# State-space mixer block and gated feed-forward block, each with layer normalization

A Trainium2 kernel in raw Bass, and a series of changes to it. Each change is traced through the code, then its result is given.

The first phase walks tiles of 512 rows, each in four chunks of 128, through projections, a four-tap convolution, a chunked state-space scan, a gated output and a squared-ReLU MLP. The tensor engine writes numbered items into PSUM banks, two for the scalar engine and three for the vector engine; order tables give each name its number, and counts such as s_ai, s_ad, s_di and s_dd announce items filled and drained. Many operands are split into a high and a low part, and beside this work low_bits and low_sum test the feed-forward weights for low bits. The second phase runs a gated layer and two Gelu layers over the stored rows, with four banks for the scalar engine, two for the vector engine and two accumulators in acc. Most orderings between engines are semaphore counts computed from the tile index.

## The inputs

The reference program's inputs, by name, type and shape:

~~~text
L0_attn_x: float32 [2, 2048, 256]
L0_attn_w_in: float32 [256, 1288]
L0_attn_conv_w: float32 [768, 4]
L0_attn_conv_b: float32 [768]
L0_attn_dt_bias: float32 [8]
L0_attn_a_log: float32 [8]
L0_attn_d_skip: float32 [8]
L0_attn_norm_w: float32 [512]
L0_attn_w_out: float32 [512, 256]
L0_attn_w_fc: float32 [256, 1024]
L0_attn_w_proj: float32 [1024, 256]
L0_ffn_w1_w: float32 [1024, 256]
L0_ffn_w1_s: float32 [1024]
L0_ffn_w2_w: float32 [1024, 256]
L0_ffn_w2_s: float32 [1024]
L0_ffn_h1_w: float32 [1024, 1024]
L0_ffn_h1_s: float32 [1024]
L0_ffn_h2_w: float32 [1024, 1024]
L0_ffn_h2_s: float32 [1024]
L0_ffn_w3_w: float32 [256, 1024]
L0_ffn_w3_s: float32 [256]
~~~

## The kernel

This version passes the check below. Parts that the changes do not touch are left out, as marked.

~~~python
from contextlib import ExitStack
import concourse.bass as bass
from concourse import mybir
F32 = mybir.dt.float32
F32R = mybir.dt.float32r
I32 = mybir.dt.int32
ALU = mybir.AluOpType
ACT = mybir.ActivationFunctionType
AX = mybir.AxisListType
P = 128
TILE = 512
CH = TILE // P
D = 256
KD = D // P
INNER = 512
KI = INNER // P
HEADS = 8
HDIM = INNER // HEADS
CONV = INNER + 2 * P
MC = CONV // P
TAPS = 4
HALO = TAPS - 1
PROJ = 2 * INNER + 2 * P + HEADS
HID = 4 * D
KH = HID // P
EPS_OUT = 1.1920929e-07
EPS_GATE = 1e-05
EPS_LN = 1e-05
LOW_BITS = 0xFFF
CONV_ORDER = (4, 5, 0, 1, 2, 3)
F_ACT = ["dt"] + [f"xbc{m}" for m in CONV_ORDER] + [f"z{c}" for c in range(CH)]
C_ACT = ["cums"] + [f"{n}{c}" for c in range(CH) for n in ("xt", "dlo", "dhi")]
M_ACT = [f"fc{j}" for j in range(KH)]
FM_ACT = F_ACT[:7] + [n for c in range(CH) for n in (f"fc{c}", f"z{c}")] + M_ACT[CH:]
C_DVE = ["gb0"]
# ... lines 36 to 38 left out
F_DVE = ["xnT0", "xnT1"]
TURN_XN = CH - 2
_at = C_DVE.index(f"wo{TURN_XN - 1}") + 1
CF_DVE = C_DVE[:_at] + F_DVE + C_DVE[_at:]
M_DVE = [f"yT{CH - 1}", f"wo{CH - 1}", "hT0", "hT1"]
FIRST = (F_ACT, F_DVE, F_DVE)
HI = lambda order: [n for n in order if "T" in n]
LOOP = (C_ACT + FM_ACT, CF_DVE + M_DVE, HI(CF_DVE + M_DVE))
LAST = (C_ACT + M_ACT, C_DVE + M_DVE, HI(C_DVE + M_DVE))
ACT_BANKS, DVE_BANKS = 2, 3
assert len(LOOP[0]) % ACT_BANKS == 0 and len(LOOP[1]) % DVE_BANKS == 0
B_ACT_BANKS, B_DVE_BANKS = 4, 2
NBA, NBD = 3 * KH, KD + KH
FFN_COLS = {"w1": (0, KD, HID), "w2": (KD * HID, KD, HID), "h1": (2 * KD * HID, KH, HID),
            "h2": ((2 * KD + KH) * HID, KH, HID), "w3": ((2 * KD + 2 * KH) * HID, KH, D)}
FFN_WORDS = (2 * KD + 2 * KH) * HID + KH * D
CHECKS = 4
# ... lines 56 to 60 left out
    def act(self, name):
        return self.base[0] + self.orders[0].index(name)
# ... lines 63 to 73 left out
def post_ln_block(nc, x, w_in, conv_w, conv_b, dt_bias, a_log, d_skip, norm_w, w_out, w_fc, w_proj,
                  w_ffn, s1, s2, sh1, sh2, s3, out, seq_len):
    N = x.shape[0]
    TILES = N // TILE
    SEQ_TILES = seq_len // TILE
    PIECE = FFN_WORDS // TILES
    LOW = PIECE // CHECKS
    assert PIECE * TILES == FFN_WORDS and LOW * CHECKS == PIECE and KH * D <= PIECE
    ctx = ExitStack()
    with ctx:
        def sb(name, shape, dt=F32, into=ctx):
            return into.enter_context(nc.sbuf_tensor(name, shape, dt))
        def sem(name):
            return ctx.enter_context(nc.semaphore(name))
# ... lines 88 to 111 left out
        STAT_STEPS = CH + 6
        rows = lambda ap, at: (ap.rearrange("n f -> (n f)")[bass.ds(at, TILE * D)]
                               .rearrange("(c p f) -> p c f", p=P, f=D))
        banks = [ctx.enter_context(nc.psum_tensor(f"bank{i}", [P, 512], F32)) for i in range(8)]
        raw = nc.dram_tensor("ffn_raw", (P, FFN_WORDS), F32, kind="Internal").ap()
        x1_dram = nc.dram_tensor("x1_rows", (N, D), F32, kind="Internal").ap()
# ... lines 118 to 128 left out
        A = lambda name, shape, dt=F32: sb(name, shape, dt, a_ctx)
# ... lines 130 to 153 left out
        RA = A("RA", [P, 2, HEADS, P])
        E = A("E", [P, 2, HEADS, P])
        Gm, Bt = A("Gm", [P, 2, P]), A("Bt", [P, 2, P])
        xt, u, ud, y = (A(n, [P, 2, INNER]) for n in ("xt", "u", "ud", "y"))
        S = A("S", [P, 2, INNER])
# ... lines 159 to 216 left out
        def m_split(eng, i, j):
            if j < CH:
                eng.wait_ge(s_ml, CH * i + j + 1)
            else:
                eng.wait_ge(s_mld, (KH - CH) * i + j - CH + 1)
        MASKS = 12
        with nc.Block() as block:
# ... lines 224 to 264 left out
            def _(pe):
                def three(o, hi, lo, rhi, rlo, first, last):
                    pe.matmul(o, lo, rhi, start=first, stop=False, skip_group_check=True)
                    pe.matmul(o, hi, rlo, start=False, stop=False, skip_group_check=True)
# ... lines 269 to 275 left out
                def dve_drained(w, name):
                    pe.wait_ge(s_dd, w.dve(name) + 1 + DVE_BANKS)
                def turn_xn(w, t):
                    pe.wait_ge(s_xn, CH * t + CH)
                    for k in range(KD):
                        b = dve_item(w, f"xnT{k}")
                        for c in range(CH):
                            last = pe.transpose(b[:, c * P:(c + 1) * P], xn[:, c, k * P:(k + 1) * P], ident[:])
                        last.then_inc(s_di, 1)
                def xbc(w, m):
                    b = act_item(w, f"xbc{m}")
                    cols = slice(INNER + m * P, INNER + (m + 1) * P)
                    for k in range(KD):
                        last = three(b[:], w_in_hi[:, k, cols], w_in_lo[:, k, cols],
                                     xnT_hi[:, k, :], xnT_lo[:, k, :], k == 0, k == KD - 1)
                    last.then_inc(s_ai, 1)
                def dt_rows(w):
# ... lines 293 to 298 left out
                    last.then_inc(s_ai, 1)
                def turn_dt(w, t):
                    pe.wait_ge(s_ad, w.act("dt") + 1 + ACT_BANKS)
                    pe.wait_ge(s_sup, CH * t + 1)
# ... lines 303 to 318 left out
                def pre(w, i, c):
                    tok = slice(c * P, (c + 1) * P)
                    b = act_item(w, f"xt{c}")
                    pe.wait_ge(s_xc, MC * i + MC)
                    for m in range(KI):
                        last = pe.transpose(b[:, m * P:(m + 1) * P], xc[:, m, tok], ident[:])
                    last.then_inc(s_ai, 1)
                    b = dve_item(w, f"gb{c}")
                    pe.transpose(b[:, P:2 * P], xc[:, KI, tok], ident[:])
                    pe.matmul(b[:, 0:P], xc[:, KI, tok], xc[:, KI + 1, tok], start=True, stop=True,
                              skip_group_check=True).then_inc(s_di, 1)
                    for half, name in enumerate(("dlo", "dhi")):
                        b = act_item(w, f"{name}{c}")
                        pe.wait_ge(s_ra, CH * i + c + 1)
                        src = RA[:, c % 2, half * 4:half * 4 + 4, :].rearrange("p h l -> p (h l)")
                        pe.matmul(b[:], tri_gt[:], src, start=True, stop=True).then_inc(s_ai, 1)
                def main(w, i, c):
                    tok = slice(c * P, (c + 1) * P)
                    b = dve_item(w, f"yoff{c}")
                    pe.wait_ge(s_sdec, CH * i + c + 1)
                    pe.matmul(b[:], xc[:, KI + 1, tok], S[:, c % 2, :], start=True, stop=True).then_inc(s_di, 1)
                    b = dve_item(w, f"ydiag{c}")
                    pe.wait_ge(s_M, CH * i + c + 1)
                    pe.wait_ge(s_u, 3 * (CH * i + c) + 2)
                    for n in range(HEADS):
                        hs = slice(n * HDIM, (n + 1) * HDIM)
                        last = pe.matmul(b[:, hs], E[:, c % 2, n, :], u[:, c % 2, hs], start=True, stop=True)
                    last.then_inc(s_di, 1)
                    pe.wait_ge(s_sup, CH * i + c + 1)
                    pe.matmul(st_bank[:], Bt[:, c % 2, :], ud[:, c % 2, :], start=True, stop=True).then_inc(s_si, 1)
                def turn_y(w, i, c):
                    b = dve_item(w, f"yT{c}")
                    pe.wait_ge(s_y, CH * i + c + 1)
                    for k in range(KI):
                        last = pe.transpose(b[:, k * P:(k + 1) * P], y[:, c % 2, k * P:(k + 1) * P], ident[:])
                    last.then_inc(s_di, 1)
                def out_rows(w, i, c):
                    b = dve_item(w, f"wo{c}")
                    dve_drained(w, f"yT{c}")
                    for k in range(KI):
                        last = three(b[:, 0:D], yT_hi[:, k, :], yT_lo[:, k, :],
                                     w_out_hi[:, k, :], w_out_lo[:, k, :], k == 0, k == KI - 1)
                    last.then_inc(s_di, 1)
# ... lines 362 to 368 left out
                def fc(w, i, j):
                    b = act_item(w, f"fc{j}")
                    if j == 0:
                        dve_drained(w, "hT1")
                    cols = slice(j * P, (j + 1) * P)
                    for k in range(KD):
                        last = three(b[:], w_fc_hi[:, k, cols], w_fc_lo[:, k, cols],
                                     hT_hi[:, k, :], hT_lo[:, k, :], k == 0, k == KD - 1)
                    last.then_inc(s_ai, 1)
                def proj(w, i, j):
                    m_split(pe, i, j)
                    if j == 0:
                        pe.wait_ge(s_pjd, CH * i + 1)
                    for c in range(CH):
                        tok = slice(c * P, (c + 1) * P)
                        o = pj_banks[c // 2][:, (c % 2) * D:(c % 2 + 1) * D]
                        last = three(o, m_hi[:, j % 2, tok], m_lo[:, j % 2, tok], w_pj_hi[:, j, :],
                                     w_pj_lo[:, j, :], j == 0 and c % 2 == 0, j == KH - 1)
                    last.then_inc(s_pj, 1)
                def iteration(w, i, more):
                    sums_of_a(w, i)
                    pre(w, i, 0)
                    for c in range(CH):
                        if c < CH - 1:
                            pre(w, i, c + 1)
                        if c > 0:
                            turn_y(w, i, c - 1)
                        main(w, i, c)
                        if c > 0:
                            out_rows(w, i, c - 1)
                        if more and c == TURN_XN:
                            turn_xn(w, i + 1)
                    if more:
                        dt_rows(w)
                        xbc(w, 4)
                    turn_y(w, i, CH - 1)
                    if more:
                        turn_dt(w, i + 1)
                        xbc(w, 5)
                    out_rows(w, i, CH - 1)
                    if more:
                        xbc(w, 0)
                    if more:
                        xbc(w, 1)
                    turn_h(w, i)
                    if more:
                        xbc(w, 2)
                        xbc(w, 3)
                    for j in range(KH):
                        fc(w, i, j)
                        if j > 0:
# ... lines 420 to 423 left out
                w = Where(FIRST, 0)
                pe.wait_ge(s_masks, MASKS)
                turn_xn(w, 0)
                pe.wait_ge(s_wlo, 1)
# ... lines 428 to 439 left out
            def _(act):
                LOG_EXP = "natural_log_exp_and_others"
                act.sem_inc(s_ad, ACT_BANKS)
                X_STEPS, DT_STEPS = CH + 1, 2
                C_STEPS = 2 * CH + CH + 1
                def item(w, name):
                    act.wait_ge(s_ai, w.act(name) + 1)
                    return banks[w.act_bank(name)]
# ... lines 448 to 450 left out
                def x_rms(step, t):
# ... lines 452 to 456 left out
                    nc.scalar.activation(rsx, lnx, ACT.Exp, scale=-0.5).then_inc(s_rsx, 1)
                def xnT(w):
                    for k in range(KD):
                        hi_part(w, f"xnT{k}", xnT_hi[:, k, :])
                def xbc(w, t, m):
                    b = item(w, f"xbc{m}")
                    if m == CONV_ORDER[0]:
                        ge(act, s_halo, t)
                    nc.scalar.activation(xp[:, m, HALO:], b[:], ACT.Copy).then_inc(s_ad, 1)
                def dt_copy(w):
                    b = item(w, "dt")
                    nc.scalar.activation(dtT[0:HEADS, :], b[0:HEADS, :], ACT.Copy).then_inc(s_ad, 1)
                def softplus(step, t):
                    act.wait_ge(s_dtv, t + 1)
                    step.link(nc.scalar.activation(ab_dt, v_dt, ACT.Abs))
                    step.link(nc.scalar.activation(e_dt, ab_dt, ACT.Exp, scale=-1.0))
                    nc.scalar.activation(ln_dt, e_dt, ACT.Ln, bias=eps[:, 2:3]).then_inc(s_dtl, 1)
# ... lines 474 to 483 left out
                def pre(w, i, c):
                    b = item(w, f"xt{c}")
                    if c >= 2:
                        act.wait_ge(s_u, 3 * (CH * i + c - 1))
                    nc.scalar.activation(xt[:, c % 2, :], b[:], ACT.Copy).then_inc(s_ad, 1)
                    for half, name in enumerate(("dlo", "dhi")):
                        b = item(w, f"{name}{c}")
                        if c >= 2:
                            act.wait_ge(s_di, w.dve(f"ydiag{c - 2}") + 1)
                        dst = E[:, c % 2, half * 4:half * 4 + 4, :].rearrange("p h l -> p (h l)")
                        nc.scalar.activation(dst, b[:], ACT.Exp).then_inc(s_ad, 1)
                def gate_rms(step, w, i, c):
                    act.wait_ge(s_y, CH * i + c + 1)
                    step.link(nc.scalar.activation(junk[:], y[:, c % 2, :], ACT.Square,
                                                   accum_out=ssy[:, c:c + 1]))
                    step.link(nc.scalar.activation(lny[:, c:c + 1], ssy[:, c:c + 1], ACT.Ln,
                                                   scale=1.0 / INNER, bias=eps[:, 1:2]))
                    nc.scalar.activation(rsy[:, c:c + 1], lny[:, c:c + 1], ACT.Exp, scale=-0.5).then_inc(s_rsy, 1)
                def yT(w, c):
                    hi_part(w, f"yT{c}", flat3(yT_hi))
                def low_sum(i, n):
                    act.wait_ge(s_low, CHECKS * i + n + 1)
                    nc.scalar.activation(low[:].bitcast(F32), low[:], ACT.Copy,
                                         accum_out=lowsum[:, bass.ds(CHECKS * i + n, 1)]).then_inc(s_sum, 1)
# ... lines 508 to 511 left out
                    act.wait_ge(s_dd, w.dve(f"wo{CH - 1}") + 1 + DVE_BANKS)
                    for c in range(CH):
                        step.link(nc.scalar.activation(junk[:, 0:D], h[:, c, :], ACT.Square,
                                                       accum_out=ssh[:, c:c + 1]))
                    step.link(nc.scalar.activation(lnh, ssh, ACT.Ln, scale=1.0 / D, bias=eps[:, 0:1]))
                    nc.scalar.activation(r2h, lnh, ACT.Exp, scale=-1.0).then_inc(s_r2h, 1)
                def fc(w, i, j):
                    b = item(w, f"fc{j}")
                    if j >= 2:
                        m_split(act, i, j - 2)
                    m = m_fc[:, j % 2, :]
                    nc.scalar.activation(m, b[:], ACT.Relu).then_inc(s_ad, 1)
                    act.wait_ge(s_ad, w.act(f"fc{j}") + 1 + ACT_BANKS)
                    nc.scalar.activation(m, m, ACT.Square).then_inc(s_m, 1)
                    if j >= 2:
                        act.wait_ge(s_pj, KH * i + j - 1)
                    act.wait_ge(s_m, KH * i + j + 1)
                    nc.scalar.activation(m_hi[:, j % 2, :], m, ACT.Copy).then_inc(s_mh, 1)
                def iteration(w, i, more):
                    per = C_STEPS + X_STEPS + DT_STEPS
                    step = Steps(act, s_as, X_STEPS + DT_STEPS + per * i)
                    act.preload_act_table_set(LOG_EXP)
                    b = item(w, "cums")
                    nc.scalar.activation(dec[:].rearrange("p n c -> p (n c)"), b[:, 0:3 * CH * HEADS],
                                         ACT.Exp).then_inc(s_ad, 1)
                    pre(w, i, 0)
                    for c in range(CH):
                        if c < CH - 1:
                            pre(w, i, c + 1)
                        if c > 0:
                            yT(w, c - 1)
                            gate_rms(step, w, i, c - 1)
                        low_sum(i, c)
                        if more and c == 1:
                            x_rms(step, i + 1)
                        if more and c == TURN_XN:
                            xnT(w)
                    if more:
                        dt_copy(w)
                        xbc(w, i + 1, 4)
                    yT(w, CH - 1)
                    gate_rms(step, w, i, CH - 1)
                    if more:
                        xbc(w, i + 1, 5)
                        xbc(w, i + 1, 0)
                        xbc(w, i + 1, 1)
                        softplus(step, i + 1)
                    hT(w)
                    if more:
                        xbc(w, i + 1, 2)
                        xbc(w, i + 1, 3)
                    h_rms(step, w)
                    for j in range(KH):
# ... lines 565 to 573 left out
                act.preload_act_table_set(LOG_EXP)
                act.wait_ge(s_masks, MASKS)
                x_rms(step, 0)
                act.wait_ge(s_stage[0], 16)
# ... lines 578 to 599 left out
                    iteration(Where(LOOP, i), i, True)
                iteration(Where(LAST, TILES - 1), TILES - 1, False)
            @block.gpsimd
            def _(pool):
                pool.memset(ident[:], 0.0).then_inc(s_masks, 1)
                pool.memset(ones[:], 1.0).then_inc(s_masks, 1)
                for n, v in enumerate((EPS_OUT, EPS_GATE, 1.0, -0.5)):
                    pool.memset(eps[:, n:n + 1], v).then_inc(s_masks, 1)
                pool.memset(S[:, 0, :], 0.0).then_inc(s_masks, 1)
                pool.memset(dtT[:], 0.0).then_inc(s_masks, 1)
                pool.wait_ge(s_masks, 2)
                pool.affine_select(out=ident[:], in_=ident[:], compare_op=ALU.not_equal, fill=1.0, base=0,
                                   pattern=[[-1, P]], channel_multiplier=1).then_inc(s_masks, 1)
                pool.affine_select(out=tri_le[:], in_=ones[:], compare_op=ALU.is_ge, fill=0.0, base=0,
                                   pattern=[[1, P]], channel_multiplier=-1).then_inc(s_masks, 1)
                pool.affine_select(out=tri_gt[:], in_=ones[:], compare_op=ALU.is_gt, fill=0.0, base=0,
                                   pattern=[[-1, P]], channel_multiplier=1).then_inc(s_masks, 1)
                pool.memset(rsv[:], 0.0).then_inc(s_masks, 1)
                for n in range(1, len(staged)):
                    st, hi, lo, _ = staged[n]
                    pool.wait_ge(s_wlo, n)
                    pool.wait_ge(s_whi, n + 1)
                    nc.gpsimd.tensor_tensor(flat3(lo), st, flat3(hi).bitcast(F32), ALU.subtract).then_inc(s_wlo, 1)
                bc = lambda ap: ap.unsqueeze(2).broadcast_to([P, HEADS, HDIM])
                heads = lambda ap: ap.rearrange("p (h d) -> p h d", h=HEADS)
                def masked_a(w, i, c):
                    if c >= 2:
                        pool.wait_ge(s_ai, w.act(f"dhi{c - 2}") + 1)
                    nc.gpsimd.tensor_tensor(
                        RA[:, c % 2, :, :],
                        a[:, c * HEADS:(c + 1) * HEADS].unsqueeze(2).broadcast_to([P, HEADS, P]),
                        tri_le[:].unsqueeze(1).broadcast_to([P, HEADS, P]), ALU.mult).then_inc(s_ra, 1)
                def iteration(w, i, more):
                    for c in range(CH):
# ... lines 634 to 636 left out
                        hs = slice(c * HEADS, (c + 1) * HEADS)
                        pool.wait_ge(s_ad, w.act(f"xt{c}") + 1 + ACT_BANKS)
                        if c >= 2:
                            pool.wait_ge(s_si, CH * i + c - 1)
                        nc.gpsimd.tensor_tensor(heads(u[:, b, :]), heads(xt[:, b, :]), bc(dt[:, hs]),
                                                ALU.mult).then_inc(s_u, 1)
                        pool.wait_ge(s_u, 3 * (CH * i + c) + 1)
                        nc.gpsimd.tensor_tensor(heads(ud[:, b, :]), heads(u[:, b, :]), bc(dec[:, 1, hs]),
                                                ALU.mult).then_inc(s_u, 1)
                        if c >= 2:
                            pool.wait_ge(s_rsy, CH * i + c - 1)
                            pool.wait_ge(s_di, w.dve(f"yT{c - 2}") + 1)
                        nc.gpsimd.tensor_tensor(heads(y[:, b, :]), heads(xt[:, b, :]), bc(dskip_b[:]),
                                                ALU.mult).then_inc(s_u, 1)
                        pool.wait_ge(s_sup, CH * i + c + 1)
                        nc.gpsimd.tensor_tensor(heads(S[:, o, :]), heads(S[:, b, :]), bc(dec[:, 2, hs]),
                                                ALU.mult).then_inc(s_sdec, 1)
                    for j in range(CH):
                        pool.wait_ge(s_mh, KH * i + j + 1)
                        nc.gpsimd.tensor_tensor(m_lo[:, j % 2, :], m_fc[:, j % 2, :], m_hi[:, j % 2, :].bitcast(F32),
                                                ALU.subtract).then_inc(s_ml, 1)
                    if more:
                        pool.wait_ge(s_a, i + 2)
                        masked_a(w, i + 1, 0)
                    pool.wait_ge(s_mv, i + 1)
                    nc.gpsimd.tensor_tensor(rsv[:], mv[:, 1, :], eps[:, 3:4].broadcast_to([P, CH]),
                                            ALU.pow).then_inc(s_rsv, 1)
                pool.wait_ge(s_a, 1)
                masked_a(Where(FIRST, 0), 0, 0)
                with pool.Fori(0, TILES - 1) as i:
# ... lines 667 to 669 left out
            def _(dve):
# ... lines 671 to 676 left out
                F_STEPS = MC * (TAPS - 1) + 4
                CM_STEPS = 2 * CH + 2 + STAT_STEPS
                def item(w, name):
                    dve.wait_ge(s_di, w.dve(name) + 1)
                    return banks[w.dve_bank(name)]
# ... lines 682 to 685 left out
                def norm_x(t):
                    dve.wait_ge(s_rsx, t + 1)
                    for c in range(CH):
                        nc.vector.tensor_scalar(xn[:, c, :], x_in[:, c, :], rsx[:, c:c + 1], None,
                                                ALU.mult).then_inc(s_xn, 1)
                def xnT(w):
                    for k in range(KD):
                        lo_part(w, f"xnT{k}", xnT_hi[:, k, :], xnT_lo[:, k, :])
                def taps(step, w, t, ms):
                    marks = {}
                    for tap in range(TAPS):
                        for m in ms:
                            src = xp[:, m, tap:tap + TILE]
                            cw = conv_w_sb[:, m, tap:tap + 1]
                            if tap == 0:
                                dve.wait_ge(s_ad, w.act(f"xbc{m}") + 1 + ACT_BANKS)
                                marks[m] = step.mark(nc.vector.tensor_scalar(xc[:, m, :], src, cw, None, ALU.mult))
                                continue
# ... lines 704 to 710 left out
                def bias_dt(t):
                    dve.wait_ge(s_dtt, t + 1)
                    nc.vector.tensor_tensor(chunks(v_dt), st_bank[:].rearrange("p (c n) -> p c n", c=CH)[:, :, 0:HEADS], per_chunk(dt_bias_b[:]),
                                            ALU.add).then_inc(s_dtv, 1)
# ... lines 715 to 727 left out
                def pre(step, w, i, c):
                    b = item(w, f"gb{c}")
                    if c >= 2:
                        dve.wait_ge(s_si, CH * i + c - 1)
                    g = step.mark(nc.vector.tensor_tensor(Gm[:, c % 2, :], b[:, 0:P], tri_le[:], ALU.mult))
                    nc.vector.tensor_copy(Bt[:, c % 2, :], b[:, P:2 * P]).then_inc(s_dd, 1)
                    dve.wait_ge(s_ad, w.act(f"dhi{c}") + 1 + ACT_BANKS)
                    step.wait(g)
                    e = E[:, c % 2, :, :]
                    nc.vector.tensor_tensor(e, e, Gm[:, c % 2, :].unsqueeze(1).broadcast_to([P, HEADS, P]),
                                            ALU.mult).then_inc(s_M, 1)
                def main(step, w, i, c):
                    yc, hs = y[:, c % 2, :], slice(c * HEADS, (c + 1) * HEADS)
                    b = item(w, f"yoff{c}")
                    dve.wait_ge(s_u, 3 * (CH * i + c) + 3)
                    nc.vector.tensor_tensor(heads(tmp[:]), heads(b[:]),
                                            dec[:, 0, hs].unsqueeze(2).broadcast_to([P, HEADS, HDIM]),
                                            ALU.mult).then_inc(s_dd, 1)
                    b = item(w, f"ydiag{c}")
                    step.link(nc.vector.tensor_tensor(yc, yc, b[:], ALU.add))
                    nc.vector.tensor_tensor(tmp[:], tmp[:], yc, ALU.add).then_inc(s_dd, 1)
                    dve.wait_ge(s_si, CH * i + c + 1)
                    dve.wait_ge(s_sdec, CH * i + c + 1)
                    o = S[:, 1 - c % 2, :]
                    ins = nc.vector.tensor_tensor(o, o, st_bank[:], ALU.add)
                    if c < CH - 1:
                        ins.then_inc(s_sup, 1)
                    else:
                        step.link(ins)
                        nc.vector.tensor_tensor(o.bitcast(I32), o.bitcast(I32),
                                                keep[:, bass.ds(i, 1)].broadcast_to([P, INNER]),
                                                ALU.bitwise_and).then_inc(s_sup, 1)
                    dve.wait_ge(s_dd, w.dve(f"ydiag{c}") + 1 + DVE_BANKS)
                    nc.vector.tensor_tensor(yc, tmp[:], z_s[:, c, :], ALU.mult).then_inc(s_y, 1)
                def yT(w, c):
                    lo_part(w, f"yT{c}", flat3(yT_hi), flat3(yT_lo))
                def add_out(w, i, c):
                    b = item(w, f"wo{c}")
                    dve.wait_ge(s_rsy, CH * i + c + 1)
                    dve.wait_ge(s_xres, i + 1)
                    nc.vector.scalar_tensor_tensor(out=h[:, c, :], in0=b[:, 0:D], scalar=rsy[:, c:c + 1],
                                                   in1=x_res[:, c, :], op0=ALU.mult, op1=ALU.add).then_inc(s_dd, 1)
                def low_bits(i, n):
                    if n == 0:
                        dve.wait_ge(s_chk, 16 * i + 16)
                    if n > 0:
                        dve.wait_ge(s_sum, CHECKS * i + n)
                    nc.vector.tensor_scalar(low[:], chk[:, n * LOW:(n + 1) * LOW].bitcast(I32), LOW_BITS, None,
                                            ALU.bitwise_and).then_inc(s_low, 1)
# ... lines 777 to 801 left out
                        nc.vector.tensor_scalar(x1[:, c, :], x1[:, c, :], mv[:, 0, c:c + 1], rsv[:, c:c + 1],
                                                ALU.subtract, ALU.mult).then_inc(s_x1, 1)
                def keep_x(t):
                    nc.vector.tensor_copy(x_res[:], x_in[:]).then_inc(s_xres, 1)
                def iteration(w, i, more):
                    per = F_STEPS + CM_STEPS
                    step = Steps(dve, s_ds, F_STEPS + per * i)
                    pre(step, w, i, 0)
                    for c in range(CH):
                        low_bits(i, c)
                        if c < CH - 1:
                            pre(step, w, i, c + 1)
                        if c > 0:
                            yT(w, c - 1)
                        if more and c == TURN_XN:
                            norm_x(i + 1)
                        main(step, w, i, c)
                        if c > 0:
                            add_out(w, i, c - 1)
                        if more and c == TURN_XN:
                            xnT(w)
                    yT(w, CH - 1)
                    if more:
                        bias_dt(i + 1)
                        taps(step, w, i + 1, (4,))
                    add_out(w, i, CH - 1)
                    hT(w)
                    xh = x_plus_h(step, w)
                    if more:
                        taps(step, w, i + 1, (5,))
                        taps(step, w, i + 1, (0, 1))
# ... lines 833 to 878 left out
        h1_sb, h2_sb = sb("h1_sb", [P, KH, HID], F32R), sb("h2_sb", [P, KH, HID], F32R)
        w3_sb = sb("w3_sb", [P, KH, D], F32R)
        scale = sb("scale", [P, 4, KH])
        s3_b = sb("s3_b", [P, D])
        x1_in, x1_res = sb("x1_in", [P, CH, D]), sb("x1_res", [P, CH, D])
        x1T_hi, x1T_lo = sb("x1T_hi", [P, KD, TILE], F32R), sb("x1T_lo", [P, KD, TILE], F32R)
        hA_hi, hA_lo = sb("hA_hi", [P, KH, TILE], F32R), sb("hA_lo", [P, KH, TILE], F32R)
        hB_hi, hB_lo = sb("hB_hi", [P, KH, TILE], F32R), sb("hB_lo", [P, KH, TILE], F32R)
        FULL = 3
        full = sb("full", [P, FULL, TILE])
        gate = sb("gate", [P, 2, TILE])
        o_sb = sb("o_sb", [P, CH, D])
        low_all = sb("low_all", [P, 1])
        inexact = sb("inexact", [1, 2])
        bn_b, mv_b = sb("bn_b", [P, CH, 6]), sb("mv_b", [P, 3, CH])
        rsv_b = sb("rsv_b", [P, CH])
        t_bank = lambda i: banks[B_ACT_BANKS + i % B_DVE_BANKS]
        g_bank = lambda i: banks[i % B_ACT_BANKS]
        acc = banks[6:8]
# ... lines 898 to 922 left out
        with nc.Block() as block:
# ... lines 924 to 955 left out
            def _(pe):
# ... lines 957 to 959 left out
                def dve_item(i, n):
                    pe.wait_ge(s_td, NBD * i + KD + n + 1)
                    return t_bank(KD + n)
                def turn(t):
                    pe.wait_ge(s_x1i, 16 * t + 16)
                    for k in range(KD):
                        b = dve_item(t, k - KD)
                        for c in range(CH):
                            last = pe.transpose(b[:, c * P:(c + 1) * P], x1_in[:, c, k * P:(k + 1) * P], ident[:])
                        last.then_inc(s_ti, 1)
                def tile(i, exact, more, first):
                    def two(o, w, hi, lo, first, last, rows_out=False):
                        for n, v in enumerate((lo, hi)):
                            ww, vv = (w, v) if exact else (w.bitcast(F32), v.bitcast(F32))
                            a_, b_ = (vv, ww) if rows_out else (ww, vv)
                            ins = pe.matmul(o, a_, b_, start=first and n == 0, stop=last and n == 1,
                                            skip_group_check=True)
                        return ins
                    pe.wait_ge(s_td, NBD * i + KD + B_DVE_BANKS)
                    for j in range(KH):
                        cols = slice(j * P, (j + 1) * P)
                        for w, b, s in ((w1_sb, act_item(i, j), s_gi), (w2_sb, dve_item(i, j), s_ti)):
                            for k in range(KD):
                                last = two(b[:], w[:, k, cols], x1T_hi[:, k, :], x1T_lo[:, k, :], k == 0, k == KD - 1)
                            last.then_inc(s, 1)
                    def channel(layer, w, hi, lo, j):
                        b = act_item(i, layer * KH + j)
                        cols = slice(j * P, (j + 1) * P)
                        for k in range(KH):
                            if j == 0:
                                pe.wait_ge(s_split, 3 * KH * i + (layer - 1) * KH + k + 1)
                            last = two(b[:], w[:, k, cols], hi[:, k, :], lo[:, k, :], k == 0, k == KH - 1)
                        last.then_inc(s_gi, 1)
                    def out_rows(j):
                        pe.wait_ge(s_split, 3 * KH * i + 2 * KH + j + 1)
                        if j == 0:
                            pe.wait_ge(s_accd, 2 * i + 1)
                        for c in range(CH):
                            tok = slice(c * P, (c + 1) * P)
                            last = two(acc[c // 2][:, (c % 2) * D:(c % 2 + 1) * D], w3_sb[:, j, :], hA_hi[:, j, tok],
                                       hA_lo[:, j, tok], j == 0 and c % 2 == 0, j == KH - 1, rows_out=True)
                        last.then_inc(s_acc, 1)
                    if first:
                        pe.wait_ge(s_h1, 16)
                    for j in range(KH):
                        channel(1, h1_sb, hA_hi, hA_lo, j)
                    if first:
                        pe.wait_ge(s_h2, 16)
                        pe.wait_ge(s_w3, 16)
                    for j in range(KH):
                        channel(2, h2_sb, hB_hi, hB_lo, j)
                        if j > 1:
                            out_rows(j - 2)
                    if more:
                        turn(i + 1)
                    out_rows(KH - 2)
                    out_rows(KH - 1)
                pe.wait_ge(s_w[0], 16)
                pe.wait_ge(s_w[1], 16)
                turn(0)
                pe.wait_ge(s_all, 1)
                pe.matmul(banks[0][0:1, 0:2], low_all[:], ones[:, 0:2], start=True, stop=True).then_inc(s_flagp, 1)
                pe.wait_ge(s_flag, 1)
                bits = pe.value_load(inexact[0:1, 0:1].bitcast(I32))
                def tiles(exact):
                    tile(0, exact, True, True)
# ... lines 1026 to 1033 left out
            def _(act):
                act.sem_inc(s_gd, B_ACT_BANKS)
                act.wait_ge(s_par, 80)
                def turned(t):
                    for k in range(KD):
                        act.wait_ge(s_ti, NBD * t + k + 1)
                        nc.scalar.activation(x1T_hi[:, k, :], t_bank(k)[:], ACT.Copy).then_inc(s_thi, 1)
                def tile(i, more):
                    def item(n):
                        act.wait_ge(s_gi, NBA * i + n + 1)
                        return g_bank(n)
                    def gate_hi(j):
                        act.wait_ge(s_td, NBD * i + KD + j + 1 + B_DVE_BANKS)
                        nc.scalar.activation(hA_hi[:, j, :], full[:, j % FULL, :], ACT.Copy).then_inc(s_ghi, 1)
                    for j in range(KH):
                        b = item(j)
                        nc.scalar.activation(gate[:, j % 2, :], b[:], ACT.Silu, scale=scale[:, 0, j:j + 1]).then_inc(s_gd, 1)
                        if j > 0:
                            gate_hi(j - 1)
                    gate_hi(KH - 1)
                    for n in range(KH, 3 * KH):
                        b = item(n)
                        act.wait_ge(s_split, 3 * KH * i + n - FULL + 1)
                        nc.scalar.activation(full[:, n % FULL, :], b[:], ACT.Gelu,
                                             scale=scale[:, 1 + n // KH, n % KH:n % KH + 1]).then_inc(s_gd, 1)
                    if more:
                        turned(i + 1)
                turned(0)
                with act.Fori(0, TILES - 1) as i:
                    tile(i, True)
                tile(TILES - 1, False)
            @block.gpsimd
            def _(pool):
                with pool.Fori(0, TILES) as i:
                    pool.wait_ge(s_mvb, i + 1)
                    nc.gpsimd.tensor_tensor(rsv_b[:], mv_b[:, 1, :], eps[:, 3:4].broadcast_to([P, CH]),
                                            ALU.pow).then_inc(s_rsb, 1)
            @block.vector
            def _(dve):
# ... lines 1073 to 1077 left out
                dve.wait_ge(s_par, 80)
                B_STEPS = 2 + STAT_STEPS
                def turned(t):
                    for k in range(KD):
                        dve.wait_ge(s_thi, KD * t + k + 1)
                        nc.vector.tensor_tensor(x1T_lo[:, k, :], t_bank(k)[:], x1T_hi[:, k, :].bitcast(F32),
                                                ALU.subtract).then_inc(s_td, 1)
                def keep_rows(t):
                    nc.vector.tensor_copy(x1_res[:], x1_in[:]).then_inc(s_kept, 1)
                def tile(i, more):
                    step = Steps(dve, s_bstep, B_STEPS * i)
                    def lo(n, hi, lo):
                        nc.vector.tensor_tensor(lo, full[:, n % FULL, :], hi.bitcast(F32), ALU.subtract).then_inc(s_split, 1)
                    def gated(j):
                        dve.wait_ge(s_ti, NBD * i + KD + j + 1)
                        dve.wait_ge(s_gd, NBA * i + j + 1 + B_ACT_BANKS)
                        if j >= FULL:
                            dve.wait_ge(s_split, 3 * KH * i + j - FULL + 1)
                        nc.vector.scalar_tensor_tensor(out=full[:, j % FULL, :], in0=t_bank(KD + j)[:],
                                                       scalar=scale[:, 1, j:j + 1], in1=gate[:, j % 2, :],
                                                       op0=ALU.mult, op1=ALU.mult).then_inc(s_td, 1)
                    def gated_lo(j):
                        dve.wait_ge(s_ghi, KH * i + j + 1)
                        lo(j, hA_hi[:, j, :], hA_lo[:, j, :])
                    for j in range(KH):
                        gated(j)
                        if j > 0:
                            gated_lo(j - 1)
                    gated_lo(KH - 1)
                    for n in range(KH, 3 * KH):
                        dve.wait_ge(s_gd, NBA * i + n + 1 + B_ACT_BANKS)
                        hi, lo_ = (hB_hi, hB_lo) if n < 2 * KH else (hA_hi, hA_lo)
                        nc.vector.tensor_copy(hi[:, n % KH, :], full[:, n % FULL, :]).then_inc(s_shi, 1)
                        dve.wait_ge(s_shi, 2 * KH * i + n - KH + 1)
                        lo(n, hi[:, n % KH, :], lo_[:, n % KH, :])
                    if more:
                        turned(i + 1)
                    dve.wait_ge(s_acc, KH * i + KH)
                    dve.wait_ge(s_store, 16 * i + 1)
                    for n in range(2):
                        nc.vector.tensor_tensor(o_sb[:, 2 * n:2 * n + 2, :], acc[n][:].rearrange("p (c n) -> p c n", c=2),
                                                s3_b[:].unsqueeze(1).broadcast_to([P, 2, D]), ALU.mult).then_inc(s_accd, 1)
                    for n in range(2):
                        o = o_sb[:, 2 * n:2 * n + 2, :]
                        dve.wait_ge(s_accd, 2 * i + n + 2)
                        step.mark(nc.vector.tensor_tensor(o, o, x1_res[:, 2 * n:2 * n + 2, :], ALU.add))
                    step.wait(step.n)
                    layer_norm_stats(step, o_sb, bn_b, mv_b, EPS_LN).then_inc(s_mvb, 1)
                    assert step.n == B_STEPS
                    if more:
                        keep_rows(i + 1)
                    dve.wait_ge(s_rsb, i + 1)
                    for c in range(CH):
                        nc.vector.tensor_scalar(o_sb[:, c, :], o_sb[:, c, :], mv_b[:, 0, c:c + 1], rsv_b[:, c:c + 1],
                                                ALU.subtract, ALU.mult).then_inc(s_o, 1)
                dve.wait_ge(s_x1i, 16)
                keep_rows(0)
                turned(0)
                with dve.Fori(0, TILES - 1) as i:
                    tile(i, True)
                tile(TILES - 1, False)
def kernel(**inputs):
    import numpy as np
    import concourse.bacc as bacc
    from concourse.bass_utils import run_bass_kernel_spmd as run
    get = lambda name: np.asarray(inputs[name])
    channels = lambda v: np.ascontiguousarray(v.reshape(-1, P).T)
    matrix = lambda v: v.T.reshape(-1, P, v.shape[0]).transpose(1, 0, 2).reshape(P, -1)
    x = get("L0_attn_x")
    batch, seq, width = x.shape
# ... lines 1148 to 1169 left out
    args = [nc.dram_tensor(n, a.shape, mybir.dt.from_np(a.dtype), kind="ExternalInput").ap()
            for n, a in arrays.items()]
    out = nc.dram_tensor("out", arrays["x"].shape, F32, kind="ExternalOutput").ap()
# ... lines 1173 to 1176 left out
~~~

## The check

Each version is built for the chip and then run in the instruction-level simulator with its race detector on. The run must end, and the outputs must be finite and agree with the reference within bounds. A version can fail by a data race (a PSUM bank conflict among them), a semaphore race, a deadlock, NaN or inf, wrong values, a read of memory that it has not written, or a refusal by the build. The simulator fills memory that was never written with NaN and refuses most reads of bytes that still belong to an earlier tile.

## Change 1, to the kernel above

~~~diff
--- before.py
+++ after.py
@@ -808,7 +808,6 @@
                     step = Steps(dve, s_ds, F_STEPS + per * i)
                     pre(step, w, i, 0)
                     for c in range(CH):
-                        low_bits(i, c)
                         if c < CH - 1:
                             pre(step, w, i, c + 1)
                         if c > 0:
@@ -820,6 +819,7 @@
                             add_out(w, i, c - 1)
                         if more and c == TURN_XN:
                             xnT(w)
+                        low_bits(i, c)
                     yT(w, CH - 1)
                     if more:
                         bias_dt(i + 1)
@@ -885,6 +885,7 @@
         hA_hi, hA_lo = sb("hA_hi", [P, KH, TILE], F32R), sb("hA_lo", [P, KH, TILE], F32R)
         hB_hi, hB_lo = sb("hB_hi", [P, KH, TILE], F32R), sb("hB_lo", [P, KH, TILE], F32R)
         FULL = 3
+        TURN, BEHIND = KH - 2, 3
         full = sb("full", [P, FULL, TILE])
         gate = sb("gate", [P, 2, TILE])
         o_sb = sb("o_sb", [P, CH, D])
~~~

The vector engine's low_bits(i, c) moves from the start of each chunk's work to its end, after xnT, and two constants not used here are added. Two things are to be checked: whether every s_low count that low_sum awaits can arrive before the vector engine needs later scalar-engine work, and whether low and chk hold the right words at each low_bits and low_sum.

On the scalar engine, chunk 2 runs `yT(w, c - 1)`, `gate_rms(step, w, i, c - 1)`, `low_sum(i, c)` and only then `xnT(w)`, because `TURN_XN = CH - 2` is 2. `low_sum` opens with `act.wait_ge(s_low, CHECKS * i + n + 1)`, which asks for 3 in the first tile. The vector engine now issues `low_bits(i, c)` last in each chunk, so chunks 0 and 1 have given 2. In chunk 2 it meets `xnT(w)` first; its `lo_part` takes `xnT_hi[:, k, :]`, which the scalar engine's `xnT(w)` writes through `hi_part`.

The circle is closed. The scalar engine stands in `low_sum` with 2 of 3 counts. The third count lies behind the vector engine's `xnT`, which needs the scalar engine's `xnT`, which lies behind that `low_sum`. Chunks 0 and 1 contain no `xnT`, so they pass.

The words themselves stay ordered: `dve.wait_ge(s_sum, CHECKS * i + n)` protects low between chunks, and `dve.wait_ge(s_chk, 16 * i + 16)` precedes the first read of chk. The first tile deadlocks.

Verdict: it deadlocks.

Result: the version deadlocked.

~~~text
DeadlockException: Deadlock detected!
simulate(): machine quiescent with 7 timeline(s) still parked — deadlock:
  Core 0: DVE waits for ACT, ACT waits for DVE.
  The program has branches, so an instruction said to be still to come may never run.
  Core 0: DVE is stuck at I-2356 (TensorTensor, kernel.py:684): activation_hi_ready (Sem118) is 4 and must be >= 5. ACT I-1386 (Activation, kernel.py:450) adds 1 on each pass of its loop, and ACT is stuck in that loop at I-6485; 13 more instructions would add to it.
  Core 0: ACT is stuck at I-6485 (FusedRegOps, just before kernel.py:506): low_bits_ready (Sem148) is 2 and must be >= 3. DVE I-2243 (TensorScalarPtr, kernel.py:775) adds 1 on each pass of its loop, and DVE is stuck in that loop at I-2356; 7 more instructions would add to it.
[cut]
~~~

## Change 2, to the kernel above

~~~diff
--- before.py
+++ after.py
@@ -518,7 +518,7 @@
                 def fc(w, i, j):
                     b = item(w, f"fc{j}")
                     if j >= 2:
-                        m_split(act, i, j - 2)
+                        act.wait_ge(s_ml, KH * i + j - 1)
                     m = m_fc[:, j % 2, :]
                     nc.scalar.activation(m, b[:], ACT.Relu).then_inc(s_ad, 1)
                     act.wait_ge(s_ad, w.act(f"fc{j}") + 1 + ACT_BANKS)
@@ -538,21 +538,20 @@
                     for c in range(CH):
                         if c < CH - 1:
                             pre(w, i, c + 1)
+                        low_sum(i, c)
                         if c > 0:
+                            gate_rms(step, w, i, c - 1)
                             yT(w, c - 1)
-                            gate_rms(step, w, i, c - 1)
-                        low_sum(i, c)
                         if more and c == 1:
                             x_rms(step, i + 1)
-                        if more and c == TURN_XN:
-                            xnT(w)
-                    if more:
+                    if more:
+                        xnT(w)
                         dt_copy(w)
                         xbc(w, i + 1, 4)
+                        xbc(w, i + 1, 5)
+                    gate_rms(step, w, i, CH - 1)
                     yT(w, CH - 1)
-                    gate_rms(step, w, i, CH - 1)
-                    if more:
-                        xbc(w, i + 1, 5)
+                    if more:
                         xbc(w, i + 1, 0)
                         xbc(w, i + 1, 1)
                         softplus(step, i + 1)
@@ -606,7 +605,6 @@
                 for n, v in enumerate((EPS_OUT, EPS_GATE, 1.0, -0.5)):
                     pool.memset(eps[:, n:n + 1], v).then_inc(s_masks, 1)
                 pool.memset(S[:, 0, :], 0.0).then_inc(s_masks, 1)
-                pool.memset(dtT[:], 0.0).then_inc(s_masks, 1)
                 pool.wait_ge(s_masks, 2)
                 pool.affine_select(out=ident[:], in_=ident[:], compare_op=ALU.not_equal, fill=1.0, base=0,
                                    pattern=[[-1, P]], channel_multiplier=1).then_inc(s_masks, 1)
~~~

On the scalar engine, fc waits on s_ml alone, low_sum and gate_rms run earlier, xnT follows the chunk loop and xbc 5 moves up; the memset of dtT goes. Two things are to be checked: whether s_ml reaches KH * i + j - 1 for every j that fc handles, and whether s_masks still reaches MASKS for the engines that wait on it.

The Pool engine raises s_ml in `for j in range(CH)`, which is 4 per tile; `m_split` counts the other four of the eight channels on s_mld. In tile 0 the new wait asks for `j - 1`: channel 5 needs 4, and channel 6 needs 5. The fifth count belongs to the next tile, behind that tile's `pool.wait_ge(s_ad, w.act(f"xt{c}") + 1 + ACT_BANKS)`, which the scalar engine serves only after `fc`. That is a deadlock, but one at the end of a tile.

`MASKS = 12`. The Pool prologue now counts ident 1, ones 1, eps 4, S 1, three `affine_select` calls 3 and rsv 1, which is 11. The dtT memset carried the twelfth.

`pe.wait_ge(s_masks, MASKS)` stands before `turn_xn(w, 0)`, and `act.wait_ge(s_masks, MASKS)` stands before `x_rms(step, 0)`. Nothing after `pool.memset(rsv[:], 0.0)` adds to s_masks, so both engines park at 11 of 12. No transpose and no row scale is ever made. This happens before any tile starts, so the s_ml fault is never reached.

Verdict: it deadlocks.

Result: the version deadlocked.

~~~text
DeadlockException: Deadlock detected!
simulate(): machine quiescent with 15 timeline(s) still parked — deadlock:
  The program has branches, so an instruction said to be still to come may never run.
  Core 0: PE is stuck at I-120 (EventSemaphore, just before kernel.py:283): masks_ready (Sem101) is 11 and must be >= 12. Everything found on this core that adds to it has run; PL I-1902 (Memset, kernel.py:6
~~~

## Change 3, to the kernel above

~~~diff
--- before.py
+++ after.py
@@ -885,6 +885,7 @@
         hA_hi, hA_lo = sb("hA_hi", [P, KH, TILE], F32R), sb("hA_lo", [P, KH, TILE], F32R)
         hB_hi, hB_lo = sb("hB_hi", [P, KH, TILE], F32R), sb("hB_lo", [P, KH, TILE], F32R)
         FULL = 3
+        TURN, BEHIND = KH - 2, 3
         full = sb("full", [P, FULL, TILE])
         gate = sb("gate", [P, 2, TILE])
         o_sb = sb("o_sb", [P, CH, D])
@@ -1007,13 +1008,13 @@
                         pe.wait_ge(s_h2, 16)
                         pe.wait_ge(s_w3, 16)
                     for j in range(KH):
+                        if more and j == TURN:
+                            turn(i + 1)
                         channel(2, h2_sb, hB_hi, hB_lo, j)
-                        if j > 1:
-                            out_rows(j - 2)
-                    if more:
-                        turn(i + 1)
-                    out_rows(KH - 2)
-                    out_rows(KH - 1)
+                        if j >= BEHIND:
+                            out_rows(j - BEHIND)
+                    for j in range(KH - BEHIND, KH):
+                        out_rows(j)
                 pe.wait_ge(s_w[0], 16)
                 pe.wait_ge(s_w[1], 16)
                 turn(0)
@@ -1056,8 +1057,8 @@
                         act.wait_ge(s_split, 3 * KH * i + n - FULL + 1)
                         nc.scalar.activation(full[:, n % FULL, :], b[:], ACT.Gelu,
                                              scale=scale[:, 1 + n // KH, n % KH:n % KH + 1]).then_inc(s_gd, 1)
-                    if more:
-                        turned(i + 1)
+                        if more and n == 2 * KH + TURN - 1:
+                            turned(i + 1)
                 turned(0)
                 with act.Fori(0, TILES - 1) as i:
                     tile(i, True)
@@ -1084,8 +1085,7 @@
                                                 ALU.subtract).then_inc(s_td, 1)
                 def keep_rows(t):
                     nc.vector.tensor_copy(x1_res[:], x1_in[:]).then_inc(s_kept, 1)
-                def tile(i, more):
-                    step = Steps(dve, s_bstep, B_STEPS * i)
+                def tile(i, more, first):
                     def lo(n, hi, lo):
                         nc.vector.tensor_tensor(lo, full[:, n % FULL, :], hi.bitcast(F32), ALU.subtract).then_inc(s_split, 1)
                     def gated(j):
@@ -1104,14 +1104,18 @@
                         if j > 0:
                             gated_lo(j - 1)
                     gated_lo(KH - 1)
+                    if not first:
+                        finish(i - 1, True)
                     for n in range(KH, 3 * KH):
                         dve.wait_ge(s_gd, NBA * i + n + 1 + B_ACT_BANKS)
                         hi, lo_ = (hB_hi, hB_lo) if n < 2 * KH else (hA_hi, hA_lo)
                         nc.vector.tensor_copy(hi[:, n % KH, :], full[:, n % FULL, :]).then_inc(s_shi, 1)
                         dve.wait_ge(s_shi, 2 * KH * i + n - KH + 1)
                         lo(n, hi[:, n % KH, :], lo_[:, n % KH, :])
-                    if more:
-                        turned(i + 1)
+                        if more and n == 2 * KH + TURN - 1:
+                            turned(i + 1)
+                def finish(i, more):
+                    step = Steps(dve, s_bstep, B_STEPS * i)
                     dve.wait_ge(s_acc, KH * i + KH)
                     dve.wait_ge(s_store, 16 * i + 1)
                     for n in range(2):
@@ -1133,9 +1137,11 @@
                 dve.wait_ge(s_x1i, 16)
                 keep_rows(0)
                 turned(0)
-                with dve.Fori(0, TILES - 1) as i:
-                    tile(i, True)
-                tile(TILES - 1, False)
+                tile(0, True, True)
+                with dve.Fori(1, TILES - 1) as i:
+                    tile(i, True, False)
+                tile(TILES - 1, False, False)
+                finish(TILES - 1, False)
 def kernel(**inputs):
     import numpy as np
     import concourse.bacc as bacc
~~~

In the second phase the next tile's transposes move before channel TURN of layer 2, out_rows trails by BEHIND channels, and the vector engine's finish is deferred into the next tile. Two things are to be checked: whether hA_hi and hA_lo stay intact until the trailing out_rows have read them, and whether x1_in, x1_res and acc keep each tile's data until finish has used them.

`out_rows(j)` waits `pe.wait_ge(s_split, 3 * KH * i + 2 * KH + j + 1)`, so slot j of hA_hi and hA_lo is written before it is read. The next writer is `gate_hi(0)` of the following tile. It waits on s_td for `gated(0)`, and that waits on s_ti for the tile's first w2 product, issued after all trailing `out_rows`. Matmuls complete in program order (the Trainium skill, "TensorE: Matmul & The Clock Gate"), so the reads are over. `gated_lo` follows through s_ghi.

`finish(i - 1, True)` runs after `gated_lo(KH - 1)` of tile i. Its s_acc target, 8 * i, was met before the tensor engine left tile i - 1. Its two drains raise s_accd from 2 * i - 1 to 2 * i + 1, exactly what `out_rows(0)` awaits before overwriting acc.

The adds read x1_res, `step.wait(step.n)` awaits them, and then `keep_rows(i)` replaces it from x1_in and posts tile i's s_kept count. The tensor engine's `turn(i + 1)` follows layer 2 channel 5, whose inputs the vector engine makes after `finish`; on the scalar and vector engines `turned(i + 1)` follows step 21, that same channel, so these waits close no circle.

Verdict: it passes the check.

Result: the version passed the check.
